# A change to a kernel

A Trainium2 kernel in raw Bass. Each change is traced through the code before it is run; then its result is given, and at the end why.

## The inputs

From the reference program:

~~~python
kernel_name = 'mk_decoder_preln_d1_seqx_r8_fc4bb7'
~~~

The reference program's inputs, by name, type and shape:

~~~text
x: float32 [32, 128, 128]
ctx_1024: float32 [32, 77, 128]
L0_attn_Wq: float32 [128, 128]
L0_attn_bq: float32 [128]
L0_attn_Wk: float32 [128, 128]
L0_attn_bk: float32 [128]
L0_attn_Wv: float32 [128, 128]
L0_attn_bv: float32 [128]
L0_attn_Wo: float32 [128, 128]
L0_attn_bo: float32 [128]
L0_attn_m: float32 [16]
L0_xattn_fm_w: float32 [8, 8]
L0_xattn_fm_b: float32 [8]
L0_xattn_fc_w: float32 [128, 256]
L0_xattn_fc_b: float32 [128]
L0_ffn_router_w: float32 [16, 128]
L0_ffn_gate_up_proj: float32 [16, 128, 256]
L0_ffn_down_proj: float32 [16, 128, 128]
L0_ffn_shared_gate_w: float32 [512, 128]
L0_ffn_shared_up_w: float32 [512, 128]
L0_ffn_shared_down_w: float32 [128, 512]
~~~

## The kernel

This version passes the check below. Parts that the changes do not touch are left out, as marked.

~~~python
import math
from contextlib import ExitStack
import concourse.bass as bass
from concourse import mybir
ALU = mybir.AluOpType
ACT = mybir.ActivationFunctionType
AX = mybir.AxisListType
F32 = mybir.dt.float32
BF16 = mybir.dt.bfloat16
I32 = mybir.dt.int32
U32 = mybir.dt.uint32
P = 128
HEADS, HD = 16, 8
EX = 2 * HD
HALF = HEADS // 2
LN_EPS, L2_EPS = 1e-5, 1e-12
PARTS = 3
Q_PART = (0, 0, 0, 1, 1, 2)
K_PART = (0, 1, 2, 0, 1, 0)
Q_RUNS = ((0, 0, 3), (3, 1, 2), (5, 2, 1))
K_RUNS = ((0, 0, 3), (3, 0, 2), (5, 0, 1))
ROWS = len(Q_PART) * EX
SHIFT_ROWS = ROWS + PARTS
def decoder_layer(nc, t, out):
    B, S, D = t["x"].shape
    KEYS = t["ctx_1024"].shape[1]
    EXPERTS, _, FF3 = t["expert_w"].shape
    FF = FF3 // 3
    SF = t["shared_gateT"].shape[1]
    CH = SF // P
    TOK = B * S
    JP = 4
    NG = B // JP
    GT = JP * S
    JK = JP * KEYS
    JA = 2
    NA = B // JA
    NBUF = 4
    RING = 8
    TILES = TOK // P + EXPERTS
    SLOTS = TILES * P
    ROW = D + 4
    assert S == D == P and FF == P and HEADS * HD == D and GT == 512
    SCORE_SCALE = float(D) ** -0.5
    UNITS = ((0, 6), (6, 11), (11, 16))
    with ExitStack() as ctx:
        def sb(name, shape, dt=F32):
            return ctx.enter_context(nc.sbuf_tensor(name, shape, dt))
        def arena(name, size):
            start = nc.sbuf_base
            ctx.enter_context(nc.sbuf_tensor(name, [P, size // 4], F32))
            def phase():
                at = [start]
                def place(n, shape, dt=F32):
                    tile = nc.alloc_sbuf_tensor_at(n, shape, dt, offset=at[0])
                    words = 1
                    for d in shape[1:]:
                        words *= d
                    at[0] += -(-words * mybir.dt.size(dt) // 32) * 32
                    assert at[0] <= start + size, (n, at[0] - start)
                    return tile
                return place
            return phase
        def sem(name):
            return ctx.enter_context(nc.semaphore(name))
        bank = [ctx.enter_context(nc.psum_tensor(f"bank{i}", [P, 512], F32)) for i in range(8)]
        qparts = nc.dram_tensor("qparts", (PARTS, EX, HEADS, TOK), BF16).ap()
        kparts = nc.dram_tensor("kparts", (PARTS, EX, HEADS, B * KEYS), BF16).ap()
        sorted_in = nc.dram_tensor("sorted_in", (SLOTS, ROW), F32).ap()
        routed = nc.dram_tensor("routed", (TOK + SLOTS, D), F32).ap()
# ... lines 71 to 76 left out
        before = sb("before_b", [P, P], BF16)
# ... lines 78 to 101 left out
        xT = sb("xT", [P, TOK])
        vals = sb("vals", [KEYS, B, HEADS, EX + 1])
        stats3 = sb("stats3", [P, B, 6])
        mv = sb("mv", [P, B, 2])
# ... lines 106 to 109 left out
        for n in ("const_in", "weights_in", "fill_set", "carried", "filled", "cast", "map_ready", "esc", "esc_dve",
# ... lines 111 to 113 left out
                  "qres", "qmid", "qlo", "ctxTp", "ctxT", "zkp", "kf", "khi", "kres", "kmid", "klo", "vp", "v_ready",
                  "ap", "amax", "neg", "mhi", "mres", "mmid", "mlo", "mTp", "mT", "bp", "expd", "avp", "avs",
                  "ones_rows", "set", "v_cur", "tavp", "rden", "avn", "t2p", "t2", "fcp", "x2", "stat3", "mean3",
                  "xb2", "std3", "xn3", "h_kept", "hTp", "hT", "lgp", "lgT", "lgtp", "lg", "r_step", "oh", "rankp",
# ... lines 118 to 121 left out
        c_in = [sem(f"c_in{i}") for i in range(2)]
        q_in = [sem(f"q_in{i}") for i in range(NBUF)]
        k_in = [sem(f"k_in{i}") for i in range(NBUF)]
        m_in = [sem(f"m_in{i}") for i in range(NBUF)]
        q_sent = [sem(f"q_sent{i}") for i in range(2)]
        k_sent = [sem(f"k_sent{i}") for i in range(2)]
# ... lines 128 to 130 left out
        def seqs(tile, g, n=JP):
            return tile[:, bass.ds(g * n, n)]
        def is_first(g):
            return isinstance(g, int) and g == 0
        def wait_on_copy(v, semaphore, value):
            v.wait_ge(semaphore, value)
            v.tensor_copy(carrier[:], eps[:])
        CONSTS = [(ident, "ident"), (headmask, "headmask"), (signs, "signs"), (signcol, "signcol"),
                  (before_f, "before"), (expert_no, "expert_no"), (tile_no, "tile_no"), (token_no, "token_no"), (slot_no, "slot_no"),
# ... lines 140 to 142 left out
        ROWS_BCAST = [(bqkv[:, 0:D], "L0_attn_bq"), (bqkv[:, D:2 * D], "L0_attn_bk"),
                      (bqkv[:, 2 * D:3 * D], "L0_attn_bv"), (bo[:], "L0_attn_bo"), (fcb[:], "L0_xattn_fc_b")]
        LATE = [(fcw, "fc_wT"), (rw, "router_wT"), (sg, "shared_gateT"), (su, "shared_upT"), (sd, "shared_downT")]
        def ap_of(a):
            return a if isinstance(a, bass.AP) else a[:]
        def sp_phase0(sp):
            sp.dma_start(xs[:, 0:JP], x_seq(0)).then_inc(x_in[0], 16)
            for dst, name in CONSTS:
                sp.dma_start(ap_of(dst), t[name]).then_inc(s["const_in"], 16)
            for dst, name in ROWS_BCAST:
                sp.dma_start(dst, t[name].rearrange("(o f) -> o f", o=1).broadcast_to([P, D])).then_inc(s["const_in"], 16)
        N_CONST = 16 * (len(CONSTS) + len(ROWS_BCAST))
        def dve_phase0(v):
# ... lines 156 to 163 left out
            v.wait_ge(s["esc"], 1)
            v.tensor_scalar(inv_scale[:, 1:2], inv_scale[:, 0:1], 1.0, None, ALU.add).then_inc(s["esc_dve"], 1)
            v.wait_ge(s["esc_dve"], 1)
            v.reciprocal(inv_scale[:, 2:3], inv_scale[:, 1:2]).then_inc(s["esc_dve"], 1)
        def act_phase0(a):
            a.wait_ge(s["const_in"], N_CONST)
            a.activation(inv_scale[:, 0:1], m_col[:], ACT.Exp, scale=-1.0).then_inc(s["esc"], 1)
            a.wait_ge(s["esc_dve"], 2)
            a.activation(inv_scale[:, 3:4], inv_scale[:, 2:3], ACT.Exp, scale=-math.log(float(S))).then_inc(s["inv_ready"], 1)
        def x_seq(g):
            return t["x"][bass.ds(g * JP, JP)].rearrange("b p f -> p b f")
        qkv = [sb(f"qkv{i}", [P, JP, 3 * D]) for i in range(2)]
        ctx_s = [sb(f"ctx{i}", [KEYS, JP, D]) for i in range(2)]
        early = arena("early", 32768)
        sb1 = early()
# ... lines 179 to 192 left out
        def sp_phase1(sp):
            sp.dma_start(seqs(xs, 1), x_seq(1)).then_inc(x_in[1], 16)
            with sp.Fori(1, NG // 2) as g2:
                for par in range(2):
                    sp.wait_ge(x_in[par], g2 * 16)
                    sp.dma_start(seqs(xs, g2 * 2 + par), x_seq(g2 * 2 + par)).then_inc(x_in[par], 16)
        def loop1(eng, step):
            step((0, 0, 0), None, None)
            step((1, 1, 0), (0, 0, 0), None)
            with eng.Fori(0, NG // 2 - 1) as g2:
                step((g2 * 2 + 2, 0, g2 + 1), (g2 * 2 + 1, 1, g2), (g2 * 2, 0, g2))
                step((g2 * 2 + 3, 1, g2 + 1), (g2 * 2 + 2, 0, g2 + 1), (g2 * 2 + 1, 1, g2))
            step(None, (NG - 1, 1, NG // 2 - 1), (NG - 2, 0, NG // 2 - 1))
            step(None, None, (NG - 1, 1, NG // 2 - 1))
        def x_of(g, j):
            return xs[:, bass.ds(g * JP + j, 1)].rearrange("p o f -> p (o f)")
        def dve_phase1(v):
            def statistics(g, k, stat, mean):
                for j in range(JP):
                    i = v.bn_stats(ln_stats[k][:, j], x_of(g, j))
                i.then_inc(s[stat], 1)
                wait_on_copy(v, s[stat], g + 1)
                for j in range(JP):
                    i = v.bn_aggr(ln_mv[k][:, j], ln_stats[k][:, j])
                i.then_inc(s[mean], 1)
            def scale_and_bias(g, k, std_s, rstd_s, bias_s):
                v.wait_ge(s[std_s], g + 1)
                v.reciprocal(ln_rstd[k][:], ln_std[k][:]).then_inc(s[rstd_s], 1)
                v.wait_ge(s[rstd_s], g + 1)
                v.scalar_tensor_tensor(out=ln_bias[k][:], in0=ln_mv[k][:, :, 0], scalar=-1.0, in1=ln_rstd[k][:],
                                       op0=ALU.mult, op1=ALU.mult).then_inc(s[bias_s], 1)
            def step(front, middle, back):
# ... lines 225 to 234 left out
                if middle:
                    v.wait_ge(s["nrm1"], g + 1)
                    v.tensor_scalar(nrm[:], nrm[:], L2_EPS, None, ALU.max).then_inc(s["nmax1"], 1)
                    v.wait_ge(s["nmax1"], g + 1)
                    v.reciprocal(rn[:], nrm[:]).then_inc(s["rn1"], 1)
# ... lines 240 to 263 left out
            def deviation(g, k, mean, std_s):
                a.wait_ge(s[mean], g + 1)
                a.activation(ln_std[k][:], ln_mv[k][:, :, 1], ACT.Sqrt, bias=eps[:]).then_inc(s[std_s], 1)
            def normalise(g, k, bias_s, dst, done):
                a.wait_ge(s[bias_s], g + 1)
                for j in range(JP):
                    i = a.activation(dst[:, j], x_of(g, j), ACT.Identity, scale=ln_rstd[k][:, j:j + 1], bias=ln_bias[k][:, j:j + 1])
                i.then_inc(s[done], 1)
# ... lines 272 to 320 left out
        def pe_phase1(pe):
            def step(front, middle, back):
                if back:
# ... lines 324 to 326 left out
                    for j in range(JP):
                        i = pe.matmul(bank[7][:, j * P:(j + 1) * P], qT[:, j * P:(j + 1) * P], mw[:, j * P:(j + 1) * P],
                                      start=True, stop=True)
                    i.then_inc(s["yp"], 1)
                if front:
# ... lines 332 to 337 left out
                    for j in range(JP):
                        pe.matmul(bank[1 + j][:, 0:3 * D], xnT[par][:, j * P:(j + 1) * P], wqkv[:],
                                  start=True, stop=True).then_inc(s["qkvp"], 1)
                if middle:
                    g, par, _ = middle
                    for j in range(JP):
# ... lines 344 to 347 left out
                        i = pe.matmul(bank[6][:, j * P:(j + 1) * P], qkv[par][:, j, 2 * D:3 * D], qkv[par][:, j, D:2 * D],
                                      start=True, stop=True)
                    i.then_inc(s["kvp"], 1)
                if back:
# ... lines 352 to 356 left out
                if middle:
                    g = middle[0]
                    pe.wait_ge(s["mt1"], g + 1)
                    for j in range(JP):
                        i = pe.matmul(bank[6][:, j * P:(j + 1) * P], mt[:, j * P:(j + 1) * P], wo[:], start=True, stop=True)
                    i.then_inc(s["mwp"], 1)
            pe.wait_ge(s["const_in"], N_CONST)
# ... lines 364 to 372 left out
        def loop2(eng, body):
            for par in range(2):
                body(par, par, 0)
            with eng.Fori(1, NG // 2) as g2:
                for par in range(2):
                    body(g2 * 2 + par, par, g2)
        def of_half(parts, a, hf, cols):
            return parts[a, :, hf * HALF:(hf + 1) * HALF, cols].rearrange("e h t -> h e t")
        def sp_phase2(sp):
            def ctx_load(g, par):
                sp.dma_start(ctx_s[par][:], t["ctx_1024"][bass.ds(g * JP, JP)].rearrange("b p f -> p b f")).then_inc(c_in[par], 16)
            for par in range(2):
                ctx_load(par, par)
            def body(g, par, g2):
                for hf in range(2):
                    sp.wait_ge(s["klo"], g * 2 + (hf + 1))
                    for a in range(PARTS):
                        sp.dma_start(of_half(kparts, a, hf, bass.ds(g * JK, JK)), kpart[hf][:, a]).then_inc(k_sent[hf], 16)
                for hf in range(2):
                    sp.wait_ge(s["qlo"], g * 2 + (hf + 1))
                    for a in range(PARTS):
                        sp.dma_start(of_half(qparts, a, hf, bass.ds(g * GT, GT)), qpart[hf][:, a]).then_inc(q_sent[hf], 16)
# ... lines 395 to 401 left out
        def pe_phase2(pe):
            def body(g, par, g2):
                pe.wait_ge(c_in[par], g2 * 16 + 16)
                for j in range(JP):
                    i = pe.transpose(bank[0][:, j * KEYS:(j + 1) * KEYS], ctx_s[par][:, j], ident[0:KEYS, 0:KEYS])
                i.then_inc(s["ctxTp"], 1)
                pe.wait_ge(s["ctxT"], g + 1)
                for hf in range(2):
                    pe.matmul(bank[1 + hf][:, 0:JK], map_w[:, hf], ctxT[:], start=True, stop=True).then_inc(s["zkp"], 1)
                for hf in range(2):
                    pe.matmul(bank[3 + hf][:], map_w[:, hf], xT[:, bass.ds(g * GT, GT)],
                              start=True, stop=True).then_inc(s["zqp"], 1)
                pe.wait_ge(s["kf"], g * 2 + 2)
                for hf in range(2):
                    for j in range(JP):
                        i = pe.transpose(bank[5 + j // 2][0:KEYS, (j % 2) * 2 * P + hf * P:(j % 2) * 2 * P + (hf + 1) * P],
                                         kf[hf][:, j * KEYS:(j + 1) * KEYS], ident[:])
                i.then_inc(s["vp"], 1)
                pe.wait_ge(s["qf"], g * 2 + 2)
                pe.wait_ge(s["v_ready"], g * 2 + 2)
            pe.wait_ge(s["xT2"], NG)
            loop2(pe, body)
        def act_phase2(a):
            def body(g, par, g2):
                a.wait_ge(s["ctxTp"], g + 1)
                a.copy(ctxT[:], bank[0][:, 0:JK]).then_inc(s["ctxT"], 1)
                for hf in range(2):
                    a.wait_ge(s["zkp"], g * 2 + (hf + 1))
                    if hf == 0 and not is_first(g):
                        a.wait_ge(s["klo"], g * 2)
                    a.activation(kf[hf][:], bank[1 + hf][:, 0:JK], ACT.Exp, bias=map_b[:, 1:2]).then_inc(s["kf"], 1)
                for hf in range(2):
                    a.wait_ge(s["zqp"], g * 2 + (hf + 1))
                    if hf == 0 and not is_first(g):
                        a.wait_ge(s["qlo"], g * 2)
                    a.activation(qf[hf][:], bank[3 + hf][:], ACT.Exp, bias=map_b[:, 1:2]).then_inc(s["qf"], 1)
                a.wait_ge(s["vp"], g + 1)
                for jj in range(2):
                    a.copy(vals[:, bass.ds(g * JP + 2 * jj, 2), :, 0:EX],
                           bank[5 + jj][0:KEYS].rearrange("p (j h e) -> p j h e", j=2, e=EX)).then_inc(s["v_ready"], 1)
            a.wait_ge(s["map_ready"], 2)
            loop2(a, body)
        def dve_phase2(v):
            def split(g, hf, src, dst, sent, names, res):
                f, hi, rest, mid, lo = names
                n = g * 2 + hf
                v.wait_ge(s[f], n + 1)
                if not is_first(g):
                    v.wait_ge(sent, g * (16 * PARTS))
                v.tensor_copy(dst[:, 0], src).then_inc(s[hi], 1)
                v.wait_ge(s[hi], n + 1)
                v.tensor_tensor(res, src, dst[:, 0], ALU.subtract).then_inc(s[rest], 1)
                v.wait_ge(s[rest], n + 1)
                v.tensor_copy(dst[:, 1], res).then_inc(s[mid], 1)
                v.wait_ge(s[mid], n + 1)
                v.tensor_tensor(dst[:, 2], res, dst[:, 1], ALU.subtract).then_inc(s[lo], 1)
            def body(g, par, g2):
                for hf in range(2):
                    split(g, hf, kf[hf][:], kpart[hf], k_sent[hf], ("kf", "khi", "kres", "kmid", "klo"), res_k[:])
                for hf in range(2):
                    split(g, hf, qf[hf][:], qpart[hf], q_sent[hf], ("qf", "qhi", "qres", "qmid", "qlo"), res_q[:])
            loop2(v, body)
        late = arena("late", 72704)
        sb3 = late()
        qst = [sb3(f"qst{i}", [SHIFT_ROWS, HEADS, JA * S], BF16) for i in range(NBUF)]
        kst = [sb3(f"kst{i}", [SHIFT_ROWS, HEADS, JA * KEYS], BF16) for i in range(NBUF)]
        mx = sb3("mx", [P, JA, HEADS])
        mres = sb3("mres_s", [P, JA, HEADS])
        mpart = sb3("mpart", [P, JA, PARTS + 1, HEADS], BF16)
        mT = [sb3(f"mT{i}", [P, S], BF16) for i in range(2)]
        prob = [sb3(f"prob{i}", [KEYS, 4, S]) for i in range(3)]
        avs = sb3("avs_s", [P, 512])
        rden = sb3("rden_s", [P, HEADS])
        avn = sb3("avn_s", [P, HEADS, EX])
        avnT = sb3("avnT", [P, 2 * P])
        vcur = [sb3(f"vcur{i}", [KEYS, HEADS, EX + 1]) for i in range(2 * JA)]
        Q_LOADS, K_LOADS = 16 * len(Q_PART), 16 * len(K_RUNS)
        def loop3(eng, body, step_a):
            step_a(0, 0, 0)
            step_a(1, 1, 0)
            body(0, 0, 0)
            with eng.Fori(0, NA // NBUF - 1) as g4:
                for r in range(NBUF):
                    body(g4 * NBUF + (r + 1), (r + 1) % NBUF, g4 + (r + 1) // NBUF)
            for g in range(NA - NBUF + 1, NA):
                body(g, g % NBUF, g // NBUF)
        def is_last(g, n=0):
            return isinstance(g, int) and g >= NA - n
        def sp_phase3(sp):
            sp.wait_ge(s["filled"], 16)
            for hf in range(2):
                sp.wait_ge(q_sent[hf], NG * 16 * PARTS)
                sp.wait_ge(k_sent[hf], NG * 16 * PARTS)
            def load(g, r, gb):
                for at, part, n in Q_RUNS:
                    for i in range(n):
                        sp.dma_start(qst[r][(at + i) * EX:(at + i + 1) * EX], qparts[part, :, :, bass.ds(g * JA * S, JA * S)]).then_inc(q_in[r], 16)
                for at, part, n in K_RUNS:
                    sp.dma_start(kst[r][at * EX:(at + n) * EX],
                                 kparts[part:part + n, :, :, bass.ds(g * JA * KEYS, JA * KEYS)].rearrange("a e h t -> (a e) h t")).then_inc(k_in[r], 16)
            def shift(g, r):
                sp.wait_ge(s["mT"], g + 1)
                for j in range(JA):
                    at = j * (PARTS + 1) * HEADS
                    sp.dma_start(qst[r][ROWS:SHIFT_ROWS, :, j * S:(j + 1) * S], mT[r % 2][at:at + PARTS * HEADS]).then_inc(m_in[r], 16)
            load(0, 0, 0)
            load(1, 1, 0)
            load(2, 2, 0)
            def step_a(g, r, gb):
                shift(g, r)
            def body(g, r, gb):
                if not is_last(g, 3):
                    if not (is_first(g)):
                        sp.wait_ge(s["bp"], g * (4 * JA))
                    load(g + 3, (r + 3) % NBUF, None)
                if not is_last(g, 2):
                    shift(g + 2, (r + 2) % NBUF)
            loop3(sp, body, step_a)
        def pe_phase3(pe):
            def scores(g, r, j):
                for u, (h0, h1) in enumerate(UNITS):
                    n = j * 3 + u
                    if not (is_first(g) and n < 2):
                        pe.wait_ge(s["amax"], g * (3 * JA) + (n - 1))
                    for h in range(h0, h1):
                        i = pe.matmul(bank[n % 2][:, (h - h0) * KEYS:(h - h0 + 1) * KEYS],
                                      qst[r][0:ROWS, h, j * S:(j + 1) * S], kst[r][0:ROWS, h, j * KEYS:(j + 1) * KEYS],
                                      start=True, stop=True)
                    i.then_inc(s["ap"], 1)
            def turn_shift(g):
                if not is_first(g):
                    pe.wait_ge(s["mT"], g)
                pe.wait_ge(s["mlo"], g + 1)
                pe.transpose(bank[7][:, 256:256 + S // 2].bitcast(BF16), mpart[:].rearrange("p j a h -> p (j a h)"),
                             ident_b[:]).then_inc(s["mTp"], 1)
            def step_a(g, r, gb):
                pe.wait_ge(q_in[r], gb * Q_LOADS + Q_LOADS)
                pe.wait_ge(k_in[r], gb * K_LOADS + K_LOADS)
                for j in range(JA):
                    scores(g, r, j)
                turn_shift(g)
            def attend(g, r, j, tails, mid):
                for u in range(5):
                    if u < 4:
                        n = j * 4 + u
                        if not (is_first(g) and n < 2):
                            pe.wait_ge(s["expd"], g * (4 * JA) + (n - 1))
                        for c in range(4):
                            h = 4 * u + c
                            i = pe.matmul(bank[2 + u % 2][0:KEYS, c * S:(c + 1) * S],
                                          kst[r][0:SHIFT_ROWS, h, j * KEYS:(j + 1) * KEYS],
                                          qst[r][0:SHIFT_ROWS, h, j * S:(j + 1) * S], start=True, stop=True)
                        i.then_inc(s["bp"], 1)
                    if u == 0 and mid:
                        mid()
                    if u < len(tails):
                        tails[u]()
                    if u > 0:
                        n = j * 4 + u - 1
                        pe.wait_ge(s["expd"], g * (4 * JA) + (n + 1))
                        if u == 1:
                            pe.wait_ge(s["v_cur"], g * JA + (j + 1))
                        if u == 1 and not (is_first(g) and j == 0):
                            pe.wait_ge(s["avs"], g * JA + j)
                        for c in range(4):
                            i = pe.matmul(bank[4][32 * c:32 * c + EX + 1, (u - 1) * P:u * P],
                                          av_lhs(g, r, j, 4 * (u - 1) + c), prob[(u - 1) % 2][:, c],
                                          start=True, stop=True)
                        i.then_inc(s["avp"], 1)
            def av_lhs(g, r, j, h):
                return vcur[(r % 2) * JA + j][:, h]
            def tail(g, j):
                def t1():
                    pe.wait_ge(s["avs"], g * JA + (j + 1))
                    for u in range(4):
                        i = pe.transpose(bank[6][:, u * P:(u + 1) * P], avs[:, u * P:(u + 1) * P], ident[:])
                    i.then_inc(s["tavp"], 1)
                def t2():
                    pe.wait_ge(s["avn"], g * JA + (j + 1))
                    for k in range(2):
                        i = pe.transpose(bank[7][:, k * P:(k + 1) * P], avn[:, k * HALF:(k + 1) * HALF].rearrange("p h e -> p (h e)"), ident[:])
                    i.then_inc(s["t2p"], 1)
                def t3():
                    pe.wait_ge(s["t2"], g * JA + (j + 1))
                    for k in range(2):
                        i = pe.matmul(bank[5][:, 0:D], avnT[:, k * P:(k + 1) * P], fcw[:, k], start=(k == 0), stop=(k == 1))
                    i.then_inc(s["fcp"], 1)
                return [lambda: None, t1, t2, t3]
            def body(g, r, gb):
                pe.wait_ge(m_in[r], gb * (16 * JA) + 16 * JA)
                first = is_first(g)
                more = not is_last(g, 2)
                rn_, gn = (r + 2) % NBUF, (gb if r < 2 else gb + 1)
                def ahead(j):
                    def f():
                        if j == 0:
                            pe.wait_ge(q_in[rn_], gn * Q_LOADS + Q_LOADS)
                            pe.wait_ge(k_in[rn_], gn * K_LOADS + K_LOADS)
                        scores(g + 2, rn_, j)
                    return f
                attend(g, r, 0, [] if first else tail(g - 1, 1), ahead(0) if more else None)
                attend(g, r, 1, tail(g, 0), ahead(1) if more else None)
                if more:
                    turn_shift(g + 2)
            pe.wait_ge(s["ones_rows"], 2)
            pe.wait_ge(s["weights_in"], 16 * len(LATE))
            loop3(pe, body, step_a)
            for f in tail(NA - 1, 1):
                f()
        def dve_phase3(v):
            def step_a(g, r, gb):
                for n in range(3 * JA):
                    maxima(g, n)
                parts(g)
            def maxima(g, n):
                h0, h1 = UNITS[n % 3]
                v.wait_ge(s["ap"], g * (3 * JA) + (n + 1))
                v.tensor_reduce(mx[:, n // 3, h0:h1], bank[n % 2][:, 0:(h1 - h0) * KEYS].rearrange("p (h k) -> p h k", k=KEYS),
                                AX.X, ALU.max).then_inc(s["amax"], 1)
            def parts(g):
                v.wait_ge(s["amax"], g * (3 * JA) + 3 * JA)
                v.tensor_scalar(mx[:], mx[:], -1.0, None, ALU.mult).then_inc(s["neg"], 1)
                v.wait_ge(s["neg"], g + 1)
                v.tensor_copy(mpart[:, :, 0], mx[:]).then_inc(s["mhi"], 1)
                v.wait_ge(s["mhi"], g + 1)
                v.tensor_tensor(mres[:], mx[:], mpart[:, :, 0], ALU.subtract).then_inc(s["mres"], 1)
                v.wait_ge(s["mres"], g + 1)
                v.tensor_copy(mpart[:, :, 1], mres[:]).then_inc(s["mmid"], 1)
                v.wait_ge(s["mmid"], g + 1)
                v.tensor_tensor(mpart[:, :, 2], mres[:], mpart[:, :, 1], ALU.subtract).then_inc(s["mlo"], 1)
            def tail(g, j, stage):
                b = g * JA + j
                if stage == 1:
                    v.wait_ge(s["tavp"], b + 1)
                    av = bank[6][:].rearrange("p (h w) -> p h w", w=32)
                    v.reciprocal(rden[:], av[:, :, EX:EX + 1].rearrange("p h o -> p (h o)")).then_inc(s["rden"], 1)
                    v.wait_ge(s["rden"], b + 1)
                    v.tensor_tensor(avn[:], av[:, :, 0:EX], rden[:].rearrange("p (h o) -> p h o", o=1).broadcast_to([P, HEADS, EX]),
                                    ALU.mult).then_inc(s["avn"], 1)
                if stage == 2:
                    v.wait_ge(s["fcp"], b + 1)
                    x_b = xs[:, bass.ds(b, 1)].rearrange("p o f -> p (o f)")
                    v.tensor_tensor(x_b, bank[5][:, 0:D], x_b, ALU.add).then_inc(s["x2"], 1)
                    wait_on_copy(v, s["x2"], b + 1)
                    v.bn_stats(stats3[:, bass.ds(b, 1)].rearrange("p o f -> p (o f)"), x_b).then_inc(s["stat3"], 1)
            def body(g, r, gb):
                first = is_first(g)
                more = not is_last(g, 2)
                for j in range(JA):
                    back = None if (first and j == 0) else ((g - 1, 1) if j == 0 else (g, 0))
                    if more:
                        maxima(g + 2, j * 3)
                        maxima(g + 2, j * 3 + 1)
                    if back:
                        tail(*back, 1)
                    if more:
                        maxima(g + 2, j * 3 + 2)
                    if back:
                        tail(*back, 2)
                    v.wait_ge(s["avp"], g * (4 * JA) + (4 * j + 4))
                    v.tensor_copy(avs[:], bank[4][:]).then_inc(s["avs"], 1)
                if more:
                    parts(g + 2)
            v.wait_ge(s["filled"], 16)
            v.memset(mpart[:], 0.0)
            for k in range(2):
                v.memset(kst[2 * k][ROWS:SHIFT_ROWS], 1.0)
                v.memset(kst[2 * k + 1][ROWS:SHIFT_ROWS], 1.0).then_inc(s["ones_rows"], 1)
            v.wait_ge(s["xb2"], 1)
            loop3(v, body, step_a)
            tail(NA - 1, 1, 1)
            tail(NA - 1, 1, 2)
        def act_phase3(a):
            def copy_shift(g, r):
                a.wait_ge(s["mTp"], g + 1)
                a.copy(mT[r % 2][:], bank[7][:, 256:256 + S // 2].bitcast(BF16)).then_inc(s["mT"], 1)
            def step_a(g, r, gb):
                copy_shift(g, r)
            def body(g, r, gb):
                first = is_first(g)
                for j in range(JA):
                    back = None if (first and j == 0) else (g * JA + j - 1)
                    for u in range(4):
                        n = j * 4 + u
                        a.wait_ge(s["bp"], g * (4 * JA) + (n + 1))
                        if not (first and n < 2):
                            a.wait_ge(s["avp"], g * (4 * JA) + (n - 1))
                        a.activation(prob[u % 2][:].rearrange("p c t -> p (c t)"), bank[2 + u % 2][0:KEYS], ACT.Exp,
                                     scale=SCORE_SCALE).then_inc(s["expd"], 1)
                        if u == 2 and back is not None:
                            a.wait_ge(s["t2p"], back + 1)
                            a.copy(avnT[:], bank[7][:, 0:2 * P]).then_inc(s["t2"], 1)
                if not is_last(g, 2):
                    copy_shift(g + 2, (r + 2) % NBUF)
            loop3(a, body, step_a)
            a.wait_ge(s["t2p"], B)
            a.copy(avnT[:], bank[7][:, 0:2 * P]).then_inc(s["t2"], 1)
        def pool_phase3(p):
            p.wait_ge(s["xn2"], NG)
            p.tensor_tensor(xs[:], xs[:], fcb[:].rearrange("p (o f) -> p o f", o=1).broadcast_to([P, B, D]),
                            ALU.add).then_inc(s["xb2"], 1)
            p.wait_ge(s["v_ready"], 2 * NG)
            p.wait_ge(s["filled"], 16)
            def copy_values(b, k):
                p.tensor_copy(vcur[k][:], vals[:, bass.ds(b, 1)].rearrange("p o h e -> p (o h) e")).then_inc(s["v_cur"], 1)
            for b in range(2 * JA):
                copy_values(b, b)
            with p.Fori(1, B // (2 * JA)) as i:
                for k in range(2 * JA):
                    p.wait_ge(s["avp"], i * (4 * 2 * JA) + (4 * (k + 1) - 4 * 2 * JA))
                    copy_values(i * (2 * JA) + k, k)
        sb4 = late()
        N_LG = B * EXPERTS
        h_rows = sb4("h_rows", [P, B, ROW])
        lgT = [sb4(f"lgT{i}", [EXPERTS, GT]) for i in range(2)]
        lg = sb4("lg_s", [P, N_LG])
        best = sb4("best", [P, B])
        wrk = sb4("wrk", [P, N_LG])
        low = sb4("low", [P, B])
        oh = sb4("oh_s", [P, N_LG])
        oh_b = sb4("oh_b", [P, N_LG], BF16)
        tot = sb4("tot", [P, N_LG])
        cum = sb4("cum", [P, N_LG])
        onesf = sb4("onesf", [P, N_LG])
        cnt = sb4("cnt", [P, EXPERTS])
        cnt_i = sb4("cnt_i", [P, EXPERTS], I32)
        tiles_f = sb4("tiles_f", [P, EXPERTS])
        tile_end = sb4("tile_end", [P, EXPERTS])
        adj = sb4("adj", [P, EXPERTS])
        esc = sb4("esc_s", [P, B])
        score = sb4("score_s", [P, B])
        posf = sb4("posf", [P, B])
        pos = sb4("pos_s", [P, B], I32)
        owner_w = sb4("owner_w", [P, TILES, EXPERTS])
        owner_f = sb4("owner_f", [P, TILES])
        owner = sb4("owner", [P, TILES], I32)
        s_g = [sb4(f"s_g{i}", [P, GT]) for i in range(2)]
        act = [sb4(f"act{i}", [P, GT]) for i in range(CH)]
        sb5 = early()
        t_row = [sb5(f"t_row{i}", [P, ROW]) for i in range(RING)]
        t_w = [sb5(f"t_w{i}", [P, FF3]) for i in range(RING)]
        t_hT = [sb5(f"t_hT{i}", [P, P]) for i in range(2)]
        t_sg = [sb5(f"t_sg{i}", [P, P]) for i in range(2)]
        t_act = [sb5(f"t_act{i}", [P, P]) for i in range(2)]
        t_no = [sb5(f"t_no{i}", [P, 1], I32) for i in range(RING)]
        t_y = [sb5(f"t_y{i}", [P, D]) for i in range(RING)]
        y_back = [sb4(f"y_back{i}", [P, JP, D]) for i in range(2)]
        def bc(ap, n):
            return ap.rearrange("p (m o) -> p m o", o=1).broadcast_to([P, ap.shape[1], n])
        def rep(ap, n):
            return ap.rearrange("p (o m) -> p o m", o=1).broadcast_to([P, n, ap.shape[1]])
        def dve_phase4(v):
            def step(i):
                steps[0] += 1
                i.then_inc(s["r_step"], 1)
                v.wait_ge(s["r_step"], steps[0])
            steps = [0]
            def gated(g, c):
                v.wait_ge(s["silu"], g * CH + (c + 1))
                v.tensor_tensor(act[c][:], bank[BK_UP[c % 2]][:], s_g[c % 2][:], ALU.mult).then_inc(s["act"], 1)
            def add_down(g, par):
                v.wait_ge(s["downp"], g + 1)
                x_g = seqs(xs, g).rearrange("p j f -> p (j f)")
                v.tensor_tensor(x_g, bank[BK_DOWN[par]][:], x_g, ALU.add).then_inc(s["x3"], 1)
# ... lines 766 to 794 left out
            v.wait_ge(s["escore"], 1)
            step(v.tensor_scalar(esc[:], score[:], 1.0, None, ALU.add))
            v.reciprocal(posf[:], esc[:]).then_inc(s["sc_ready"], 1)
            gated(0, 1)
# ... lines 799 to 804 left out
            gated(0, 2)
            first, last = tot3[:, :, 0], cum3[:, :, B - 1]
            step(v.tensor_tensor(cnt[:], last, first, ALU.subtract))
            step(v.tensor_scalar(cnt[:], cnt[:], float(P - 1), None, ALU.add))
            step(v.tensor_copy(cnt_i[:], cnt[:]))
            step(v.tensor_scalar(cnt_i[:], cnt_i[:], 7, None, ALU.logical_shift_right))
            step(v.tensor_copy(tiles_f[:], cnt_i[:]))
            step(v.tensor_tensor_scan(out=tile_end[:], data0=onesf[:, 0:EXPERTS], data1=tiles_f[:], initial=0.0,
                                      op0=ALU.mult, op1=ALU.add))
            step(v.tensor_tensor(adj[:], tile_end[:], tiles_f[:], ALU.subtract))
            step(v.scalar_tensor_tensor(out=adj[:], in0=adj[:], scalar=float(P), in1=first, op0=ALU.mult, op1=ALU.subtract))
            gated(0, 3)
            step(v.tensor_tensor(tot3, tot3, bc(adj[:], B), ALU.add))
# ... lines 818 to 824 left out
            step(v.tensor_reduce(owner_f[:], owner_w[:], AX.X, ALU.add))
            step(v.tensor_scalar(owner_f[:], owner_f[:], float(EXPERTS - 1), None, ALU.min))
            v.tensor_copy(owner[:], owner_f[:]).then_inc(s["etile"], 1)
            for c in range(1, CH):
# ... lines 829 to 838 left out
            def mul(n, r):
                v.wait_ge(s["tsilu"], n + 1)
                v.tensor_tensor(t_act[r % 2][:], bank[2 + r % 2][:, P:2 * P], t_sg[r % 2][:], ALU.mult).then_inc(s["tact"], 1)
            def leave(n, r, k):
                v.wait_ge(s["tyd"], n + 1)
                if not (isinstance(n, int) and n < RING):
                    v.wait_ge(t_out[r], k * 16)
                v.tensor_copy(t_no[r][:], t_row[r][:, D:D + 1].bitcast(I32))
                v.tensor_copy(t_y[r][:], bank[4 + r % 2][:, 0:D]).then_inc(s["ty"], 1)
            def body(n, r, k):
                if not last_tile(n, 1):
                    mul(n + 1, (r + 1) % RING)
                leave(n, r, k)
# ... lines 852 to 856 left out
        BK_GATE, BK_UP, BK_DOWN = (0, 1), (2, 7), (3, 4)
        BK_LOGITS, BK_LG = (2, 5), 6
        BK_RANK, BK_COUNT = 5, 6
        SCALED = -(-B // (2 * CH - 1))
        def loop_shared(eng, body):
            body(0, 0)
            body(1, 1)
            with eng.Fori(1, NG // 2) as g2:
                for k in range(2):
                    body(g2 * 2 + k, k)
        def last_tile(n, lead):
            return isinstance(n, int) and n >= TILES - lead
        def loop_tiles(eng, body):
            for n in range(RING):
                body(n, n, 0)
            with eng.Fori(1, TILES // RING - 1) as k:
                for r in range(RING):
                    body(k * RING + r, r, k)
            for n in range(TILES - RING, TILES):
                body(n, n % RING, n // RING)
        def act_phase4(a):
# ... lines 878 to 890 left out
            def shared(g, par):
                for c in range(CH):
                    a.wait_ge(s["gup"], g * CH + (c + 1))
                    if not (is_first(g) and c < 2):
                        a.wait_ge(s["act"], g * CH + (c - 1))
                    a.activation(s_g[c % 2][:], bank[BK_GATE[c % 2]][:], ACT.Silu).then_inc(s["silu"], 1)
# ... lines 897 to 904 left out
            def turned(n, r):
                a.wait_ge(s["tTp"], n + 1)
                a.copy(t_hT[r % 2][:], bank[0 + r % 2][:, 0:P]).then_inc(s["tT"], 1)
            def gated(n, r):
                a.wait_ge(s["tgup"], n + 1)
                a.activation(t_sg[r % 2][:], bank[2 + r % 2][:, 0:P], ACT.Silu).then_inc(s["tsilu"], 1)
            def body(n, r, k):
                if not last_tile(n, 2):
                    turned(n + 2, (r + 2) % RING)
                if not last_tile(n, 1):
                    gated(n + 1, (r + 1) % RING)
                if not (isinstance(n, int) and n < 2) and not last_tile(n, RING - 2):
                    load_rows(n + (RING - 2), (r + RING - 2) % RING)
            def load_rows(n, r):
                if not (isinstance(n, int) and n < RING):
                    a.wait_ge(s["ty"], n - (RING - 1))
                a.dma_start(t_row[r][:], sorted_in[bass.ds(n * P, P)]).then_inc(t_in[r], 16)
# ... lines 922 to 928 left out
        def pool_phase4(p):
# ... lines 930 to 939 left out
            for b in range(B):
                p.indirect_dma_start(out=sorted_in, out_offset=bass.IndirectOffsetOnAxis(ap=pos[:, b:b + 1].bitcast(U32), axis=0),
                                     in_=h_rows[:, b], in_offset=None).then_inc(s["scat"], 16)
            def body(n, r, k):
                if not is_first(n):
                    p.wait_ge(s["carried"], n)
                p.wait_ge(s["ty"], n + 1)
                p.tensor_tensor(carrier_p[:], eps_p[:], eps_p[:], ALU.add).then_inc(s["carried"], 1)
                p.indirect_dma_start(out=routed, out_offset=bass.IndirectOffsetOnAxis(ap=t_no[r][:].bitcast(U32), axis=0),
                                     in_=t_y[r][:], in_offset=None).then_inc(t_out[r], 16)
            loop_tiles(p, body)
        def pe_phase4(pe):
            for i in range(NG + 2):
# ... lines 953 to 959 left out
                if 1 <= i <= NG:
                    pe.wait_ge(s["hT"], i)
                    pe.matmul(bank[BK_LOGITS[i % 2]][0:EXPERTS], rw[:], xT[:, (i - 1) * GT:i * GT], start=True, stop=True).then_inc(s["lgp"], 1)
                if i >= 2:
                    pe.wait_ge(s["lgT"], i - 1)
# ... lines 965 to 968 left out
            def down(g, par, c):
                pe.wait_ge(s["act"], g * CH + (c + 1))
                for j in range(JP):
                    i = pe.matmul(bank[BK_DOWN[par]][:, j * D:(j + 1) * D], act[c][:, j * P:(j + 1) * P], sd[:, c],
                                  start=(c == 0 and j == 0), stop=(c == CH - 1), skip_group_check=True)
                if c == CH - 1:
                    i.then_inc(s["downp"], 1)
            def shared(g, par):
                first = is_first(g)
                for c in range(CH):
                    if not (first and c < 2):
                        pe.wait_ge(s["act"], g * CH + (c - 1))
                    pe.matmul(bank[BK_GATE[c % 2]][:], sg[:, c * P:(c + 1) * P], xT[:, bass.ds(g * GT, GT)], start=True, stop=True)
                    pe.matmul(bank[BK_UP[c % 2]][:], su[:, c * P:(c + 1) * P], xT[:, bass.ds(g * GT, GT)],
                              start=True, stop=True).then_inc(s["gup"], 1)
                    if c > 0:
                        down(g, par, c - 1)
                    elif not first:
                        down(g - 1, 1 - par, CH - 1)
                    if first and c == 1:
                        pe.wait_ge(s["oh"], 1)
                        pe.matmul(bank[BK_RANK][:], before[:], oh_b[:], start=True, stop=True)
                        pe.matmul(bank[BK_COUNT][:], ones_b[:], oh_b[:], start=True, stop=True).then_inc(s["rankp"], 1)
            loop_shared(pe, shared)
            down(NG - 1, 1, CH - 1)
            def turn(n, r, k):
                pe.wait_ge(t_in[r], k * 32 + 32)
                i = pe.transpose(bank[0 + r % 2][:, 0:P], t_row[r][:, 0:D], ident[:])
                i.then_inc(s["tTp"], 1)
            def gate_up(n, r):
                pe.wait_ge(s["tT"], n + 1)
                if not (isinstance(n, int) and n < 2):
                    pe.wait_ge(s["tact"], n - 1)
                pe.matmul(bank[2 + r % 2][:, 0:P], t_w[r][:, 0:FF], t_hT[r % 2][:], start=True, stop=True)
                pe.matmul(bank[2 + r % 2][:, P:2 * P], t_w[r][:, FF:2 * FF], t_hT[r % 2][:], start=True, stop=True).then_inc(s["tgup"], 1)
            def body(n, r, k):
                if not last_tile(n, 2):
                    turn(n + 2, (r + 2) % RING, k + (r + 2) // RING)
                if not last_tile(n, 1):
                    gate_up(n + 1, (r + 1) % RING)
                pe.wait_ge(s["tact"], n + 1)
                if not (isinstance(n, int) and n < 2):
                    pe.wait_ge(s["ty"], n - 1)
                pe.matmul(bank[4 + r % 2][:, 0:D], t_act[r % 2][:], t_w[r][:, 2 * FF:FF3], start=True, stop=True).then_inc(s["tyd"], 1)
            pe.wait_ge(s["x3"], NG)
            turn(0, 0, 0)
# ... lines 1015 to 1017 left out
        def sp_phase4(sp):
            def load_ring(n0, again):
                expert = [sp.value_load(owner[0:1, bass.ds(n0 + r, 1)], min_val=0, max_val=EXPERTS - 1) for r in range(RING)]
                for r in range(RING):
                    if again:
                        sp.wait_ge(s["tyd"], n0 + (r + 1 - RING))
                    sp.dma_start(t_w[r][:], t["expert_w"][bass.ds(expert[r], 1)].rearrange("o h f -> (o h) f")).then_inc(t_in[r], 16)
            sp.wait_ge(s["etile"], 1)
            load_ring(0, False)
            with sp.Fori(1, TILES // RING) as k:
                load_ring(k * RING, True)
            for r in range(RING):
                sp.wait_ge(t_out[r], TILES // RING * 16)
# ... lines 1031 to 1038 left out
        def store(sp, g):
            sp.wait_ge(s["res_add"], g + 1)
            sp.dma_start(out[g * JP:(g + 1) * JP].rearrange("b p f -> p b f"), xs[:, g * JP:(g + 1) * JP]).then_inc(s["res_out"], 16)
        fill = late()("fill", [P, TILES, ROW])
        def sp_fill(sp):
            sp.wait_ge(s["fill_set"], 2)
            sp.dma_start(sorted_in.rearrange("(p j) r -> p j r", p=P), fill[:]).then_inc(s["filled"], 16)
            for dst, name in LATE:
                sp.dma_start(ap_of(dst), t[name]).then_inc(s["weights_in"], 16)
        def pool_fill(p):
            p.memset(eps_p[:], 0.0)
            p.memset(fill[:], 0.0).then_inc(s["fill_set"], 1)
            p.wait_ge(s["const_in"], N_CONST)
            p.wait_ge(s["fill_set"], 1)
            p.tensor_copy(fill[:, :, D:D + 1].bitcast(I32).rearrange("p j o -> p (j o)"), slot_no[:]).then_inc(s["fill_set"], 1)
        block = ctx.enter_context(nc.Block())
        @block.sync
        def _(sp):
            sp_phase0(sp)
            sp_phase1(sp)
            sp_fill(sp)
            sp_phase2(sp)
            sp_phase3(sp)
            sp_phase4(sp)
        @block.gpsimd
        def _(p):
            pool_fill(p)
            pool_phase1(p)
            pool_phase3(p)
            pool_phase4(p)
        @block.tensor
        def _(pe):
            pe_phase1(pe)
            pe_phase2(pe)
            pe_phase3(pe)
            pe_phase4(pe)
        @block.vector
        def _(v):
            dve_phase0(v)
            dve_phase1(v)
            dve_phase2(v)
            dve_phase3(v)
            dve_phase4(v)
        @block.scalar
        def _(a):
            act_phase0(a)
            act_phase1(a)
            act_phase2(a)
            act_phase3(a)
            act_phase4(a)
def kernel(**inputs):
# ... lines 1090 to 1093 left out
    B, S, D = x.shape
# ... lines 1095 to 1102 left out
    arrays["fm_wT"] = np.tile(fm_w.T, (HEADS, 2 * HALF * 2)).reshape(P, 2, P)
    arrays["fm_b"] = np.tile(np.asarray(inputs["L0_xattn_fm_b"]), HEADS).reshape(P, 1)
# ... lines 1105 to 1113 left out
    arrays["ident"] = np.eye(P, dtype=f32)
    arrays["headmask"] = (r[:, None] // HD == r[None, :] // HD).astype(f32)
    sign = np.where(r % EX < HD, 1, -1)
    arrays["signs"] = np.stack([np.where(r[:, None] // HD == hf * HALF + r[None, :] // EX, sign[None, :], 0)
                                for hf in range(2)], axis=1).astype(f32)
    arrays["signcol"] = sign.astype(f32).reshape(P, 1)
    arrays["before"] = (r[:, None] < r[None, :]).astype(f32)
    arrays["expert_no"] = np.tile(np.arange(experts, dtype=f32), (P, 1))
    arrays["tile_no"] = np.tile(np.arange(tiles, dtype=f32), (P, 1))
    arrays["token_no"] = (np.arange(B)[None, :] * P + r[:, None]).astype(np.int32)
    arrays["slot_no"] = (B * S + np.arange(P * tiles).reshape(P, tiles)).astype(np.int32)
    nc = bacc.Bacc("TRN2", target_bir_lowering=False, num_devices=1)
    feed, t = {}, {}
    for name, a in arrays.items():
        a = np.ascontiguousarray(a)
        feed[f"in_{name}"] = a
        t[name] = nc.dram_tensor(f"in_{name}", a.shape, mybir.dt.from_np(a.dtype), kind="ExternalInput").ap()
    out = nc.dram_tensor("out_x", (B, S, D), F32, kind="ExternalOutput").ap()
# ... lines 1132 to 1135 left out
~~~

## The check

Each version is built for the chip and then run in the instruction-level simulator with its race detector on. The run must end, and the outputs must be finite and agree with the reference within bounds. A version can fail by a data race, a semaphore race, a deadlock, NaN or inf, wrong values, a read of memory that it has not written, or a refusal by the build. The simulator fills memory that was never written with NaN and refuses most reads of bytes that still belong to an earlier tile.

## Change 1, to the kernel above

~~~diff
--- before.py
+++ after.py
@@ -508,26 +508,27 @@
             load(1, 1, 0)
             load(2, 2, 0)
             def step_a(g, r, gb):
-                shift(g, r)
+                if g == 0:
+                    shift(g, r)
             def body(g, r, gb):
                 if not is_last(g, 3):
                     if not (is_first(g)):
                         sp.wait_ge(s["bp"], g * (4 * JA))
                     load(g + 3, (r + 3) % NBUF, None)
-                if not is_last(g, 2):
-                    shift(g + 2, (r + 2) % NBUF)
+                if not is_last(g, 1):
+                    shift(g + 1, (r + 1) % NBUF)
             loop3(sp, body, step_a)
         def pe_phase3(pe):
-            def scores(g, r, j):
-                for u, (h0, h1) in enumerate(UNITS):
-                    n = j * 3 + u
-                    if not (is_first(g) and n < 2):
-                        pe.wait_ge(s["amax"], g * (3 * JA) + (n - 1))
-                    for h in range(h0, h1):
-                        i = pe.matmul(bank[n % 2][:, (h - h0) * KEYS:(h - h0 + 1) * KEYS],
-                                      qst[r][0:ROWS, h, j * S:(j + 1) * S], kst[r][0:ROWS, h, j * KEYS:(j + 1) * KEYS],
-                                      start=True, stop=True)
-                    i.then_inc(s["ap"], 1)
+            def scores(g, r, j, u):
+                h0, h1 = UNITS[u]
+                n = j * len(UNITS) + u
+                if not (is_first(g) and n < 2):
+                    pe.wait_ge(s["amax"], g * (len(UNITS) * JA) + (n - 1))
+                for h in range(h0, h1):
+                    i = pe.matmul(bank[n % 2][:, (h - h0) * KEYS:(h - h0 + 1) * KEYS],
+                                  qst[r][0:ROWS, h, j * S:(j + 1) * S], kst[r][0:ROWS, h, j * KEYS:(j + 1) * KEYS],
+                                  start=True, stop=True)
+                i.then_inc(s["ap"], 1)
             def turn_shift(g):
                 if not is_first(g):
                     pe.wait_ge(s["mT"], g)
@@ -538,9 +539,11 @@
                 pe.wait_ge(q_in[r], gb * Q_LOADS + Q_LOADS)
                 pe.wait_ge(k_in[r], gb * K_LOADS + K_LOADS)
                 for j in range(JA):
-                    scores(g, r, j)
-                turn_shift(g)
-            def attend(g, r, j, tails, mid):
+                    for u in range(len(UNITS)):
+                        scores(g, r, j, u)
+                if g == 0:
+                    turn_shift(g)
+            def attend(g, r, j, tails, ahead):
                 for u in range(5):
                     if u < 4:
                         n = j * 4 + u
@@ -552,8 +555,8 @@
                                           kst[r][0:SHIFT_ROWS, h, j * KEYS:(j + 1) * KEYS],
                                           qst[r][0:SHIFT_ROWS, h, j * S:(j + 1) * S], start=True, stop=True)
                         i.then_inc(s["bp"], 1)
-                    if u == 0 and mid:
-                        mid()
+                    if u < len(UNITS):
+                        ahead(u)
                     if u < len(tails):
                         tails[u]()
                     if u > 0:
@@ -578,6 +581,8 @@
                     i.then_inc(s["tavp"], 1)
                 def t2():
                     pe.wait_ge(s["avn"], g * JA + (j + 1))
+                    if j == JA - 1 and not is_last(g, 2):
+                        pe.wait_ge(s["mT"], g + 3)
                     for k in range(2):
                         i = pe.transpose(bank[7][:, k * P:(k + 1) * P], avn[:, k * HALF:(k + 1) * HALF].rearrange("p h e -> p (h e)"), ident[:])
                     i.then_inc(s["t2p"], 1)
@@ -593,16 +598,17 @@
                 more = not is_last(g, 2)
                 rn_, gn = (r + 2) % NBUF, (gb if r < 2 else gb + 1)
                 def ahead(j):
-                    def f():
-                        if j == 0:
+                    def f(u):
+                        if j == 0 and u == 0 and more:
                             pe.wait_ge(q_in[rn_], gn * Q_LOADS + Q_LOADS)
                             pe.wait_ge(k_in[rn_], gn * K_LOADS + K_LOADS)
-                        scores(g + 2, rn_, j)
+                        if j == 0 and u == 1 and not is_last(g, 1):
+                            turn_shift(g + 1)
+                        if more:
+                            scores(g + 2, rn_, j, u)
                     return f
-                attend(g, r, 0, [] if first else tail(g - 1, 1), ahead(0) if more else None)
-                attend(g, r, 1, tail(g, 0), ahead(1) if more else None)
-                if more:
-                    turn_shift(g + 2)
+                attend(g, r, 0, [] if first else tail(g - 1, 1), ahead(0))
+                attend(g, r, 1, tail(g, 0), ahead(1))
             pe.wait_ge(s["ones_rows"], 2)
             pe.wait_ge(s["weights_in"], 16 * len(LATE))
             loop3(pe, body, step_a)
@@ -676,7 +682,8 @@
                 a.wait_ge(s["mTp"], g + 1)
                 a.copy(mT[r % 2][:], bank[7][:, 256:256 + S // 2].bitcast(BF16)).then_inc(s["mT"], 1)
             def step_a(g, r, gb):
-                copy_shift(g, r)
+                if g == 0:
+                    copy_shift(g, r)
             def body(g, r, gb):
                 first = is_first(g)
                 for j in range(JA):
@@ -688,11 +695,11 @@
                             a.wait_ge(s["avp"], g * (4 * JA) + (n - 1))
                         a.activation(prob[u % 2][:].rearrange("p c t -> p (c t)"), bank[2 + u % 2][0:KEYS], ACT.Exp,
                                      scale=SCORE_SCALE).then_inc(s["expd"], 1)
+                        if j == 0 and u == 1 and not is_last(g, 1):
+                            copy_shift(g + 1, (r + 1) % NBUF)
                         if u == 2 and back is not None:
                             a.wait_ge(s["t2p"], back + 1)
                             a.copy(avnT[:], bank[7][:, 0:2 * P]).then_inc(s["t2"], 1)
-                if not is_last(g, 2):
-                    copy_shift(g + 2, (r + 2) % NBUF)
             loop3(a, body, step_a)
             a.wait_ge(s["t2p"], B)
             a.copy(avnT[:], bank[7][:, 0:2 * P]).then_inc(s["t2"], 1)
~~~

### Trace

1. The hunks, in order:
 - SP `step_a`: the shift is issued for g = 0 only. SP `body`: `shift(g + 2)` becomes `shift(g + 1)`, with guard `is_last(g, 1)`. It touches mT, qst rows 96:99, m_in and the mT semaphore.
 - PE `scores` handles one unit u per call. It touches banks 0/1, amax and ap.
 - PE `step_a`: three unit calls per j, and `turn_shift` for g = 0 only.
 - PE `attend`: `ahead(u)` is called for u = 0, 1, 2, before `tails[u]`.
 - PE `t2`: a new wait on mT ≥ g+3 when j == 1 (bank 7).
 - PE `body`: `turn_shift(g + 1)` at j = 0, u = 1; the turn at the end is gone.
 - ACT: `copy_shift(0)` in step_a, and `copy_shift(g + 1)` after exp n = 1 of j = 0; the copy at the end is gone.

2. Counts of turns and copies. PE turns 0 in step_a(0), then g+1 in body g for g = 0..NA-2, so NA turns in all. ACT copies 0 and then 1..NA-1 under the same guard, and SP shifts the same set. For dynamic g, `is_last` is False on all three engines, and loop3 runs those bodies only up to NA-4. Static bodies follow: NA-2 handles NA-1, and NA-1 handles none. The numbers mTp ≥ g+2 and mT ≥ g+2 match index g+1.

3. Does `scores` keep its numbering? `n = j * len(UNITS) + u` with three units equals j*3+u, so ap and amax advance by 6 per g as in DVE `maxima`. For g+2, n = 0 the wait is amax ≥ 6(g+2)-1, the last reader of bank 0. For n = 1 it is 6(g+2), the last reader of bank 1. Each bank write still follows its reader.

4. Can DVE overwrite mpart before the delayed transpose reads it? At the start, `parts(1)` follows maxima(1,5), whose ap count of 12 comes after turn_shift(0) on PE. The Trainium skill's TensorE page says MATMULs start and complete in program order, so turn 0 has read mpart. In body 0, turn_shift(1) waits mlo ≥ 2, hence parts(1) is finished. `parts(2)` needs amax ≥ 18, hence ap up to n = 5 of g = 2; units 1..5 are issued after turn 1. In a middle body g, parts(g+2) likewise follows ap of unit (g+2, 1), issued after turn g+1. At g = NA-2 no later `parts` exists. The mpart reuse is ordered both ways.

5. Bank 7, turn against ACT reads. turn_shift(g+1) waits mT ≥ g+1, so the copy of g has left columns 256:320. The other ACT reader is the avnT copy of columns 0:256. The latest such read before the turn belongs to tail(g-1, 0), and its `t3` waited `s["t2"]` in attend(g-1, 1). The next t2 is at u = 2, after the turn. No overlap there.

6. Bank 7, t2 against the new copy: does PE write columns 0:256 while ACT reads 256:320? The PSUM page of the Trainium skill counts disjoint columns of one bank and quadrant as a collision. In attend(g, 0) at u = 2, PE has only waited expd ≥ 8g+1 from the bp issue and expd ≥ 8g+1 from the AV at u = 1. ACT copies after exp n = 1, count 8g+2, so expd alone does not order this.
 The new line does: for tail(g-1, 1), `pe.wait_ge(s["mT"], g + 3)` evaluates to mT ≥ g+2, exactly copy g+1.
 At g = 1 the wait is 3, copy 2. At g = NA-2 the tail index is NA-3, the guard holds and the wait is NA. At g = NA-1 the tail index is NA-2 and the guard drops the wait, with no copy pending.
 For tail(g, 0) in attend(g, 1), PE waited expd ≥ 8g+4, which ACT issues after the copy in its FIFO queue. For that ACT order the exp's increment follows the copy's completion.

7. mT buffer reuse. copy_shift(g+1) writes mT[(g+1)%2], last read by shift(g-1). PE body g-1 began with m_in of g-1 at its full 32 for that trip, and ACT later waited bp counts of that body. Those DMAs have landed. (r+1)%4 keeps the parity of g+1. The first write of mT[1], in body 0, has no earlier reader.

8. qst rows 96:99. shift(g+1) writes slot (g+1)%4, whose previous user is attend(g-3). SP waited bp ≥ 8(g-2) in body g-2 before load(g+1), and this shift comes later in SP order. PE reads these rows only after `m_in[r]` ≥ gb*32+32 in body g+1. The next increments of that m_in come from shift(g+5), which needs mT ≥ g+6 and so a PE body well past the wait. A sum of two different trips cannot satisfy it.

9. Deadlock at the start? SP: loads 0, 1, 2, shift(0), then in body 0 load(3) with no bp wait, then shift(1) on mT ≥ 2. PE body 0: m_in[0] from shift(0), bp 1, q_in[2] from the early load, scores unit 0 (amax ≥ 11, given by DVE step_a(1)), then bp 2, turn 1 (mT ≥ 1, mlo ≥ 2), scores unit 1 on amax ≥ 12. ACT: exp 1, exp 2 on bp 2, copy on mTp ≥ 2. All are reachable.

10. A middle body g. SP body g-1 issued load(g+2) and shift(g) before waiting again, so PE body g has q_in for g+2. turn_shift(g+1) needs mlo ≥ g+2 from `parts(g + 1)` at the end of DVE body g-1, which needs only avp of body g-1. DVE then takes units 0 and 1, and stage 1 on tavp from t1 at u = 1. PE at u = 2 issues unit 2 (amax ≥ 6(g+2)+1, already given by unit 0) before t2 waits avn and mT. ACT reaches the copy after bp 8g+2 and avp ≥ 8g, neither needing t2. PE t3 at u = 3 waits the avnT copy, which follows exp 8g+3; its bp was issued at u = 2 and avp ≥ 8g+1 came from u = 1. No cycle.

11. Second half. Units 3, 4, 5 wait amax +2, +3, +4, that is maxima 1, 2, 3. DVE finishes 0..2 in j = 0 and takes 3, 4 before stage 1 and 5 after it. t1 at u = 1 waits avs 2g+1, which DVE issues before j = 1. The order stays feasible.

12. Other buffers under the spread scores. Bank 6: t1 waits for an avs that DVE issues after its previous stage 1. Bank 5: t3 depends on avn, issued after the previous stage 2. avnT: the ACT copy waits a t2p that follows the previous t3. None relied on the scores being bunched at u = 0.

13. Operands and names: the transpose, the copy and the DMA are the same instructions on the same tiles. `ahead` as a parameter of `attend` is always a callable, and scores inside it are guarded by `more`. No allocation changes. act_phase4 and other phase-4 lines are partly left out; the last mT read is covered by PE's m_in wait in body NA-1.

14. Forecast: no fault is found. The riskiest new access is the t2 transpose into bank 7 beside ACT's shift copy, and `pe.wait_ge(s["mT"], g + 3)` closes it with the exact count. The slot, mpart and mT reuses are closed by ap order, bp and m_in. The change should pass.

Verdict before the run: it passes the check (chance of passing: 93 in 100).

### Result

The version passed the check.

## Why change 1 passed

A near version failed with a data race:

~~~text
PsumBankConflict: PSUM bank conflict (core 0): PE WRITE(bank7) and the earlier Activation READ(bank7) both use PSUM bank 7, partitions 0-31, and nothing orders them: the earlier instruction is Activation instruction #200 and engine PE is only synchronized with Activation instructions through #198.
Prior Instruction I-5640 : ACT TensorCopy wait:S[mTp]>=R[Activation_tmp_5637] out=[dt.bfloat16@mT0_92_set:[[128, 128], [1, 128]]] in=[dt.bfloat16@bank7_set+512:[[1024, 128], [1, 128]]]  update:S[mT]++1
[cut]
~~~

From that version to this one:

~~~diff
--- before.py
+++ after.py
@@ -582,4 +582,6 @@
                 def t2():
                     pe.wait_ge(s["avn"], g * JA + (j + 1))
+                    if j == JA - 1 and not is_last(g, 2):
+                        pe.wait_ge(s["mT"], g + 3)
                     for k in range(2):
                         i = pe.transpose(bank[7][:, k * P:(k + 1) * P], avn[:, k * HALF:(k + 1) * HALF].rearrange("p h e -> p (h e)"), ident[:])
~~~

The riskiest place is bank 7. The change moves ACT's `copy_shift(g + 1` to just after the exp that makes `expd` 8g+2. In the same body PE runs `t2` of tail(g-1, 1) at u = 2. There PE has waited only for `expd` ≥ 8g+1, so `expd` does not cover the copy.

`pe.wait_ge(s["mT"], g + 3)`, called with index g-1, asks for `mT` ≥ g+2, exactly the count left by the copy of g+1.

The near version lacks only these two lines. Its message names a PE write to bank 7 against the ACT copy `#200` into `mT0`, with PE synchronized only through `#198`. That fits the exp 8g+1, exp 8g+2, copy order. The PE instruction is not named; it is likely this `t2` transpose. A copy into `mT0` has even g+1, so likely g = 1, the first body with both this tail and the copy.

In the earlier kernel the copy closed ACT's body, so the next body's `expd` wait already covered it.

The rule is that two engines must be ordered on one bank and quadrant, even at disjoint columns. The message reports the conflict by bank and partitions, and the skill's PSUM page adds that disjoint columns still collide.

On a chip. No chip run of this version is shown, and a pass in the simulator leaves that open.

The trace in hindsight. Step 6 decided it: it found the gap between 8g+1 and the copy, and closed it with the exact `mT` count. One side remark is false. Step 10 says `parts(g + 1)` sits in a DVE body that "needs only avp of body g-1"; `parts` also waits `amax` ≥ 6(g+1)+6, and that body waits on `ap`, `tavp` and `fcp` too. PE issues those scores and tails within body g-1, so the absence of a cycle stands. Step 10's "before waiting again" is also loose: `shift(g)` itself waits `mT` ≥ g+1, but `load(g+2)` comes before that wait, so its conclusion about `q_in` stands. The other counts recompute as written. The pass settles, for the simulator, the start-up order and the reuse of `mpart`, `mT` and `qst`. No step depended on left-out lines.

To carry over. When a PSUM read by one engine is moved within a software-pipelined body, recount, for each write of another engine to that bank, whether its latest wait covers the read's new place, disjoint columns included.
